# A change to a kernel

A Trainium2 kernel in raw Bass. Each change is traced through the code before it is run; then its result is given, and at the end why.

## The inputs

From the reference program:

~~~python
kernel_name = 'mk_adaln_ffn_d2_seqx_r8_e47c89'
~~~

The reference program's inputs, by name, type and shape:

~~~text
x: float32 [32, 32, 256]
itok_B_0_7: int32 [32]
fside_8xS_0: float32 [8, 32]
L0_cond_weights: float32 [8, 32, 32]
L0_ffn_gate_w: float32 [32, 256]
L0_ffn_w11: float32 [32, 128, 256]
L0_ffn_w33: float32 [32, 128, 256]
L0_ffn_w22: float32 [32, 256, 128]
L0_ffn_sw1: float32 [256, 256]
L0_ffn_sw2: float32 [256, 256]
L0_ffn_sw3: float32 [256, 256]
L1_cond_weights: float32 [8, 32, 32]
L1_ffn_w_up: float32 [512, 256]
L1_ffn_w_down: float32 [256, 512]
~~~

## The kernel

This version passes the check below. Parts that the changes do not touch are left out, as marked.

~~~python
from contextlib import ExitStack
import numpy as np
import concourse.bass as bass
from concourse import mybir
P = 128
B, S, D = 32, 32, 256
N = B * S
NT = N // P
NPAIR = NT // 2
BPT = P // S
KD = D // P
SUBJ = 8
E, INTER = 32, 128
GROUPS, TOPK_G, TOPK = 8, 4, 6
ROUTE_SCALE = 2.5
SHARED = 2
EA = E + SHARED
# ... lines 18 to 24 stand in the diff
HOT = 4
UP = 512
KU = UP // P
QMAX = 127.0
EPS = 1e-5
MAGIC = 12582912.0
# ... lines 31 to 33 left out
I32 = mybir.dt.int32
ALU = mybir.AluOpType
ACT = mybir.ActivationFunctionType
AX = mybir.AxisListType
C_ID = 0
C_HAD = C_ID + P
C_LOWER = C_HAD + 3 * P
# ... lines 41 to 44 left out
def build(nc, x, subj_rows, bias, gate, experts, cond, w_up, w_down, consts, out, xf_dram, y_dram):
    ctx = ExitStack()
    with ctx:
        def sb(name, shape, dt=F32):
            return ctx.enter_context(nc.sbuf_tensor(name, shape, dt))
        def sem(name):
            return ctx.enter_context(nc.semaphore(name))
        ps = ctx.enter_context(nc.psum_tensor("ps", [P, 8, 512], F32))
        X = sb("X", [P, NT, D])
        cst = sb("cst", [P, C_END])
        ident, had, lower = (cst[:, c:c + P] for c in (C_ID, C_HAD, C_LOWER))
# ... lines 56 to 58 left out
        token = cst[:, C_TOKEN:C_TOKEN + NT]
        identb = sb("identb", [P, P], BF16)
        lowerb = sb("lowerb", [P, P], BF16)
        onesb = sb("onesb", [P, P], BF16)
# ... lines 63 to 68 stand in the diff
        subj_mask = sb("subj_mask", [P, NT, SUBJ])
        bias_s = sb("bias_s", [P, SUBJ])
        bias_t = sb("bias_t", [P, NT, SUBJ])
# ... lines 72 to 75 left out
        gate_s = sb("gate_s", [P, KD, E])
        rows_area = sb("rows_area", [P, NT * D])
        rows = rows_area[:, :].rearrange("p (i d) -> p i d", i=NT)
        xcT = rows_area[:, :].rearrange("p (a n) -> p a n", a=KD)
        xT_area = sb("xT_area", [P, NT * D])
        xT = xT_area[:, :].rearrange("p (k n) -> p k n", k=KD)
        scores = sb("scores", [P, NT, E])
# ... lines 83 to 86 left out
        smask = sb("smask", [P, NT, E])
        stop8 = sb("stop8", [P, NT, 8])
        srep = sb("srep", [P, NT, E])
        chosen = sb("chosen", [P, NT, E], BF16)
        wsum = sb("wsum", [P, NT])
        wrec = sb("wrec", [P, NT])
# ... lines 93 to 143 stand in the diff
        q2t = wc_area[:, :].rearrange("p (t c) -> p t c", t=2)
        tern = sb("tern", [P, 2, KD * UP], BF16)
        amax1, m1, qs1, f1, fsq, guard2, amax2, m2, qs2, f2 = (
            sb(n, [P, NT]) for n in "amax1 m1 qs1 f1 fsq guard2 amax2 m2 qs2 f2".split())
        def named(names):
            return [sem(name) for name in names.split()]
# ... lines 150 to 163 stand in the diff
        qs1_ready, q1t_ready, q1_ready, q1T_psum, q1T_ready = named("qs1_ready q1t_ready q1_ready q1T_psum q1T_ready")
# ... lines 165 to 178 stand in the diff
            sp.dma_start(subj[:, :], subj_rows).then_inc(small_in, 16)
            sp.dma_start(bias_s[:, :], bias).then_inc(small_in, 16)
            sp.dma_start(cond_w[:, :, :, :], cond).then_inc(small_in, 16)
            sp.dma_start(X[:, :, :], x).then_inc(x_in, 16)
            sp.dma_start(gate_s[:, :, :], gate).then_inc(gate_in, 16)
            sp.dma_start(W[:, E:EA, :], experts[E:EA].rearrange("e p c -> p e c")).then_inc(sw_in, 16)
            def load_experts(e):
                sp.dma_start(W[:, e:e + WCHUNK, :], experts[e:e + WCHUNK].rearrange("e p c -> p e c")).then_inc(w_in, 16)
# ... lines 187 to 208 stand in the diff
            sp.wait_ge(out_done, 16 * NT)
        @block.gpsimd
        def _(pool):
# ... lines 212 to 252 stand in the diff
        def _(pe):
            T = nc.tensor
            pe.wait_ge(x_in, 16)
            for i in range(NT):
                pe.wait_ge(cond_ready, i // 2 + 1)
                T.matmul(halfbank(i // 2)[:, i % 2, :], cond_bd[:, 0, i, :], X[:, i, :], start=True, stop=True).then_inc(rows_psum, 1)
            pe.wait_ge(filled, 1)
            for q in range(NPAIR):
# ... lines 261 to 263 left out
                for t in range(2):
                    for k in range(KD):
                        at = k * 256 + t * P
                        mm = T.transpose(ps[:, 4 + q % 2, at:at + P], rows[:, 2 * q + t, k * P:(k + 1) * P], ident)
                mm.then_inc(xT_psum, 1)
            pe.wait_ge(gate_in, 16)
            for i in range(NT):
                pe.wait_ge(xT_ready, i // 2 + 1)
                for k in range(KD):
                    mm = T.matmul(ps[:, 7, i * E:(i + 1) * E], xT[:, k, i * P:(i + 1) * P], gate_s[:, k, :],
# ... lines 274 to 283 left out
            def sh_down(s):
# ... lines 285 to 289 left out
                for t in range(2):
                    mm = T.matmul(halfbank(q)[:, t, :], h[:, s % 2, t, :], W[:, e, 512:512 + D],
                                  start=False, stop=(e == EA - 1), skip_group_check=True)
                mm.then_inc(sy, 1)
            def ranks():
                pe.wait_ge(chosen_ready, 1)
                T.matmul(ps[:, 7, 256:512], lowerb[:, :], chosen[:, :, :].rearrange("p i e -> p (i e)"), start=True, stop=False)
                for j in range(NT - 1):
                    mm = T.matmul(ps[:, 7, 256 + (j + 1) * E:512].rearrange("p (i e) -> p i e", e=E), onesb[:, :],
                                  chosen[:, j, :].unsqueeze(1).broadcast_to([P, NT - 1 - j, E]),
                                  start=False, stop=(j == NT - 2))
                for j in range(NT):
                    mm = T.matmul(ps[:, 7, 0:E], onesb[:, :], chosen[:, j, :], start=(j == 0), stop=(j == NT - 1))
                mm.then_inc(rank_psum, 1)
            def tile_experts():
                pe.wait_ge(tile_e_ready, 1)
                pe.wait_ge(place_ready, 1)
                T.matmul(ps[0:1, 7, 64:64 + TILES], tile_e[:, :], ident[:, 0:TILES], start=True, stop=True).then_inc(tile_e_psum, 1)
            def invert(i):
                pe.wait_ge(token_tile_ready, i + 1)
                pe.wait_ge(expert_ready, 1)
                for k in range(TOPK):
# ... lines 312 to 317 stand in the diff
            sh_down(0)
            ranks()
            sh_gate_up(2)
# ... lines 321 to 327 left out
            sh_down(3)
            invert(2)
            invert(3)
# ... lines 331 to 342 stand in the diff
                        mm = T.transpose(ps[:, u % 2, at:at + P], xg[:, u % UNROLL, t, k * P:(k + 1) * P], ident)
                mm.then_inc(xa_psum, 1)
            def gate_up(s0, u, n=2):
                pe.wait_ge(w_now_ready, s0 + (u + 1))
                pe.wait_ge(xgT_ready, s0 + (u + 1))
                for t in range(n):
                    for c in range(2):
                        for k in range(KD):
                            at = k * 256 + c * INTER
                            mm = T.matmul(halfbank(2 + u % 2)[:, t, c * P:(c + 1) * P], w_now[:, u % 2, t, at:at + INTER],
                                          xgT[:, u % 2, t, k, :], start=(k == 0), stop=(k == KD - 1))
                mm.then_inc(gu_ready, 1)
            def down(es, s0, u, n=2, first=False):
                pe.wait_ge(h_ready, s0 + (u + 1))
                if not first:
                    pe.wait_ge(y_copied, s0 + (u - 1))
                for t, e in enumerate(es[2 * u:2 * u + n]):
                    mm = T.matmul(halfbank(6 + u % 2)[:, t, :], h[:, u % 2, t, :],
                                  W[:, bass.ds(e, 1), 512:512 + D], start=True, stop=True)
                mm.then_inc(y_psum, 1)
            def round_(s0, first=False, last=False):
                es = experts_of(mybir.EngineType.PE, s0, UNROLL)
                for u in range(UNROLL):
                    if not last or u + 2 < UNROLL:
                        turn_in(s0, u + 2, tiles_in(u + 2, last))
                    if not last or u + 1 < UNROLL:
                        gate_up(s0, u + 1, tiles_in(u + 1, last))
                    down(es, s0, u, tiles_in(u, last), first and u < 2)
            pe.wait_ge(slots_ready, 1)
            pe.wait_ge(base_ready, 2)
            turn_in(0, 0)
            turn_in(0, 1)
# ... lines 375 to 396 stand in the diff
                    mm = T.matmul(ps[:, 0, a * P:(a + 1) * P], X[:, i, a * P:(a + 1) * P], cond_bd[:, 1, i, :],
                                  start=True, stop=True)
                mm.then_inc(xc_psum, 1)
            def hadamard1(i):
# ... lines 401 to 403 left out
                for a in range(KD):
                    mm = T.matmul(ps[:, 1, 0:D], xcT[:, a, i * P:(i + 1) * P], had_rows[a], start=(a == 0), stop=(a == KD - 1))
                mm.then_inc(hd_psum, 1)
            def turn1(i):
                pe.wait_ge(q1_ready, i + 1)
                for k in range(KD):
                    mm = T.transpose(ps[:, 1, k * P:(k + 1) * P], q1t[:, i, k * P:(k + 1) * P], ident)
                mm.then_inc(q1T_psum, 1)
            def up(i):
                pe.wait_ge(q1T_ready, i + 1)
                if i == 0:
                    pe.wait_ge(tern_ready, 1)
                if i >= 2:
                    pe.wait_ge(r_ready, i - 1)
                for m in range(KU):
                    for k in range(KD):
                        mm = T.matmul(ps[:, 2 + i % 2, m * P:(m + 1) * P], tern[:, 0, k * UP + m * P:k * UP + (m + 1) * P],
                                      q1T[:, k, i * P:(i + 1) * P], start=(k == 0), stop=(k == KD - 1))
                mm.then_inc(up_psum, 1)
            def hadamard2(i):
# ... lines 424 to 426 left out
                for a in range(KU):
                    mm = T.matmul(ps[:, 4 + i % 2, a * P:(a + 1) * P], r4[i % 2][:, a, :], had, start=True, stop=True)
                mm.then_inc(f_psum, 1)
            def turn2(i):
                pe.wait_ge(q2_ready, i + 1)
                for a in range(KU):
                    mm = T.transpose(ps[:, 4 + i % 2, a * P:(a + 1) * P], q2t[:, i % 2, a * P:(a + 1) * P], ident)
                mm.then_inc(q2T_psum, 1)
            def down2(i):
                pe.wait_ge(q2T_ready, i + 1)
                if i >= 1:
                    pe.wait_ge(final_ready, i)
                for a in range(KU):
# ... lines 440 to 450 stand in the diff
        def _(act):
            A = nc.scalar
            for i in range(NT):
                act.wait_ge(rows_psum, i // 2 * 2 + 2)
                A.activation(rows[:, i, :], halfbank(i // 2)[:, i % 2, :], ACT.Identity, bias=bias_row[:, i:i + 1]
                             ).then_inc(rows_ready, 1)
            act.wait_ge(logits_psum, 1)
            A.activation(scores[:, :, :].rearrange("p i e -> p (i e)"), ps[:, 7, 0:NT * E], ACT.Sigmoid).then_inc(scores_ready, 1)
            def sh_silu(s):
                act.wait_ge(sgu, s + 1)
                A.activation(sg[:, s % 2, :, :].rearrange(flat2), halfbank(4 + s % 2)[:, 0, :], ACT.Silu).then_inc(ssg, 1)
            def base(q):
                act.wait_ge(sy, SH - NPAIR + q + 1)
                A.copy(X[:, 2 * q:2 * q + 2, :].rearrange(flat2), ps[:, q, :]).then_inc(base_ready, 1)
            def scale_tile(i):
                act.wait_ge(hot_ready, i + 1)
                if i >= HOT:
                    act.wait_ge(hot_used, i + 1 - HOT)
                A.activation(token_tile[:, i % HOT, :, :], hot_tile[:, i % HOT, :, :], ACT.Copy, scale=token[:, i:i + 1]
                             ).then_inc(token_tile_ready, 1)
# ... lines 471 to 483 left out
            def copy_w(es, s0, u, n=2):
                if not isinstance(s0, int) or s0 + u >= 2:
                    act.wait_ge(gu_ready, s0 + (u - 1))
                for t, e in enumerate(es[:n]):
                    ins = A.copy(w_now[:, u % 2, t, :], W[:, bass.ds(e, 1), 0:KD * 2 * INTER].rearrange("p a c -> p (a c)"))
                ins.then_inc(w_now_ready, 1)
            act.wait_ge(expert_ready, 1)
            es = experts_of(mybir.EngineType.Activation, 0, 2)
            act.wait_ge(w_in, 16 * (E // WCHUNK))
            copy_w(es, 0, 0)
            base(NPAIR - 1)
            def copy_in(s0, u, n=2):
                act.wait_ge(xa_psum, s0 + (u + 1))
                A.copy(xgT_area[:, u % 2 * 512:u % 2 * 512 + n * D], ps[:, u % 2, 0:n * D]).then_inc(xgT_ready, 1)
            def silu(s0, u, n=2):
                act.wait_ge(gu_ready, s0 + (u + 1))
                A.activation(sg[:, u % 2, 0:n, :], halfbank(2 + u % 2)[:, 0:n, 0:INTER], ACT.Silu).then_inc(sg_ready, 1)
            def round_(s0, last=False):
                es = experts_of(mybir.EngineType.Activation, s0 + 2, UNROLL - 2 if last else UNROLL)
                for u in range(UNROLL):
                    if not last or u + 2 < UNROLL:
                        copy_in(s0, u + 2, tiles_in(u + 2, last))
                        copy_w(es[2 * u:], s0, u + 2, tiles_in(u + 2, last))
                    if not last or u + 1 < UNROLL:
                        silu(s0, u + 1, tiles_in(u + 1, last))
            copy_in(0, 0)
# ... lines 510 to 532 stand in the diff
                act.wait_ge(qs1_ready, i + 1)
                A.activation(q1t[:, i, :], ps[:, 1, 0:D], ACT.Identity, bias=magic[:, :], scale=qs1[:, i:i + 1]
                             ).then_inc(q1t_ready, 1)
            def copy_q1(i):
                act.wait_ge(q1T_psum, i + 1)
                A.activation(q1T[:, :, i * P:(i + 1) * P], ps[:, 1, 0:D].rearrange("p (k n) -> p k n", k=KD), ACT.Identity,
                             bias=neg_magic[:, :]).then_inc(q1T_ready, 1)
            def squared_relu(i):
# ... lines 541 to 543 left out
                A.activation(r[i % 2], ps[:, 2 + i % 2, :].rearrange("p (m n) -> p m n", m=KU), ACT.Relu).then_inc(r_ready, 1)
                act.wait_ge(r_ready, i + 1)
                A.activation(r2[i % 2], r[i % 2], ACT.Square).then_inc(r2_ready, 1)
            def round2(i):
# ... lines 548 to 550 left out
                A.activation(q2t[:, i % 2, :], ps[:, 4 + i % 2, :], ACT.Identity, bias=magic[:, :], scale=qs2[:, i:i + 1]
                             ).then_inc(q2t_ready, 1)
            def copy_q2(i):
                act.wait_ge(q2T_psum, i + 1)
                if i >= 2:
                    act.wait_ge(d_psum, i - 1)
# ... lines 557 to 563 stand in the diff
        def _(v):
            chained = [0]
            def link(ins):
                chained[0] += 1
                ins.then_inc(dve_chain, 1)
                v.wait_ge(dve_chain, chained[0])
            V = nc.vector
            def bc(ap, dims, shape):
                for d in dims:
                    ap = ap.unsqueeze(d)
                return ap.broadcast_to(shape)
# ... lines 575 to 581 left out
            def spread(area):
                return area[:, :].rearrange("p (i n s) -> p i n s", i=NT, n=SUBJ)
            def condition(layer, cond_t, i0, n):
                at = slice(i0, i0 + n)
                link(V.tensor_tensor(cond_t[:, at, :, :], bc(cond_w[:, layer, :, :], [1], [P, n, SUBJ, S]),
                                     bc(subj_mask[:, at, :], [3], [P, n, SUBJ, S]), ALU.mult))
                link(V.tensor_reduce(cond_sel[:, layer, at, :], cond_t[:, at, :, :].rearrange("p i n s -> p i s n"), AX.X, ALU.add))
                V.tensor_tensor(cond_bd[:, layer, at, :].rearrange("p i (j s) -> p i j s", j=BPT),
                                bc(cond_sel[:, layer, at, :], [2], [P, n, BPT, S]),
                                bc(bc(diag, [1], [P, n, BPT]), [3], [P, n, BPT, S]), ALU.mult).then_inc(cond_ready, 1)
# ... lines 592 to 618 left out
            for i in range(NT):
                ins = V.max(stop8[:, i, :], smask[:, i, :])
            link(ins)
            link(V.memset(stop8[:, :, TOPK:], -1.0))
            for i in range(NT):
                ins = V.match_replace(srep[:, i, :], stop8[:, i, :], smask[:, i, :], -2.0)
            link(ins)
            link(V.tensor_scalar(smask[:, :, :], smask[:, :, :], 0.0, None, ALU.is_ge))
            V.scalar_tensor_tensor(chosen[:, :, :], srep[:, :, :], 0.0, smask[:, :, :], ALU.is_lt, ALU.mult).then_inc(chosen_ready, 1)
            v.wait_ge(chosen_ready, 1)
            sh_mul(1)
            v.wait_ge(rank_psum, 1)
            link(V.tensor_scalar(tiles_of[:, :], ps[:, 7, 0:E], 1.0 / P, 0.5 - 0.5 / P, ALU.mult, ALU.add))
            link(V.tensor_scalar(tiles_of[:, :], tiles_of[:, :], MAGIC, MAGIC, ALU.add, ALU.subtract))
            link(V.tensor_tensor_scan(tiles_end[:, :], ones[:, 0:E], tiles_of[:, :], 0.0, ALU.mult, ALU.add))
            link(V.tensor_tensor(tiles_from[:, :], tiles_end[:, :], tiles_of[:, :], ALU.subtract))
# ... lines 635 to 655 stand in the diff
            def one_hot(i):
                if i >= HOT:
                    v.wait_ge(hot_used, i + 1 - HOT)
# ... lines 659 to 727 stand in the diff
                link(V.tensor_reduce(amax1[:, at], ps[:, 1, 0:D], AX.X, ALU.max, apply_absolute_value=True))
                link(V.tensor_scalar(m1[:, at], amax1[:, at], EPS * float(D) ** 0.5, 1.0 / QMAX, ALU.max, ALU.mult))
                V.reciprocal(qs1[:, at], m1[:, at]).then_inc(qs1_ready, 1)
            def clip1(i):
                v.wait_ge(q1t_ready, i + 1)
                V.tensor_scalar(q1t[:, i, :], q1t[:, i, :], MAGIC + QMAX, MAGIC - QMAX, ALU.min, ALU.max).then_inc(q1_ready, 1)
            def factors1(i):
# ... lines 735 to 739 left out
            def mix(i):
# ... lines 741 to 747 left out
                V.tensor_tensor(c[:, 1, :, :], b[:, 0, :, :], b[:, 1, :, :], ALU.subtract).then_inc(mixed_ready, 1)
            def stats2(i):
# ... lines 750 to 752 left out
                link(V.scalar_tensor_tensor(m2[:, at], amax2[:, at], 1.0 / QMAX, guard2[:, at], ALU.mult, ALU.max))
                V.reciprocal(qs2[:, at], m2[:, at]).then_inc(qs2_ready, 1)
                V.scalar_tensor_tensor(f2[:, at], m2[:, at], w_tot[:, 1:2], fsq[:, at], ALU.mult, ALU.mult)
            def clip2(i):
                v.wait_ge(q2t_ready, i + 1)
                q = q2t[:, i % 2, :]
                V.tensor_scalar(q, q, MAGIC + QMAX, MAGIC - QMAX, ALU.min, ALU.max).then_inc(q2_ready, 1)
            def final(i):
# ... lines 761 to 767 stand in the diff
    m = np.ones((1, 1), np.float32)
    while m.shape[0] < n:
        m = np.block([[m, m], [m, -m]])
    return m
def constants():
    c = np.zeros((P, C_END), np.float32)
# ... lines 774 to 780 left out
def kernel(**inputs):
# ... lines 782 to 797 left out
    arrays = {
# ... lines 799 to 804 left out
        "w_up": inward(a["L1_ffn_w_up"]).reshape(P, KD * UP),
        "w_down": a["L1_ffn_w_down"].T.reshape(KU, P, D).transpose(1, 0, 2).reshape(P, KU * D),
        "consts": constants(),
    }
    arrays = {k: np.ascontiguousarray(v) for k, v in arrays.items()}
# ... lines 810 to 816 stand in the diff
    return res.results[0]["out_0"].reshape(B, S, D)
~~~

## The check

Each version is built for the chip and then run in the instruction-level simulator with its race detector on. The run must end, and the outputs must be finite and agree with the reference within bounds. A version can fail by a data race, a semaphore race, a deadlock, NaN or inf, wrong values, a read of memory that it has not written, or a refusal by the build. The simulator fills memory that was never written with NaN and refuses most reads of bytes that still belong to an earlier tile.

## Change 1, to the kernel above

~~~diff
--- before.py
+++ after.py
@@ -18,7 +18,10 @@
 WCOLS = KD * 2 * INTER + D
 TILES_MAX = N * TOPK // P + E - 1
 TILES = -(-TILES_MAX // 8) * 8
-UNROLL = 4
+UNROLL = 8
+YR = 4
+EARLY = 4
+ROW = D + E
 STEPS = TILES // 2
 ROUNDS = STEPS // UNROLL
 LAST_TILES = TILES_MAX - 2 * (STEPS - 1)
@@ -63,6 +66,7 @@
         ones = sb("ones", [P, P])
         iota_k = sb("iota_k", [P, P, TOPK], F16)
         magic = sb("magic", [P, 1])
+        zeros = sb("zeros", [P, D])
         neg_magic = sb("neg_magic", [P, 1])
         subj = sb("subj", [P, NT], I32)
         subj_f = sb("subj_f", [P, NT])
@@ -93,51 +97,48 @@
         tiles_of = sb("tiles_of", [P, E])
         tiles_end = sb("tiles_end", [P, E])
         tiles_from = sb("tiles_from", [P, E])
+        slots_from = sb("slots_from", [P, E])
         begun = sb("begun", [P, E])
         tile_e = sb("tile_e", [P, 1])
         expert_of = sb("expert_of", [1, TILES], I32)
-        turnover = srep
         place = sb("place", [P, NT, E])
         place8 = sb("place8", [P, NT, 8])
         part8 = sb("part8", [P, NT, 8], F16)
         tile8 = sb("tile8", [P, NT, 8], F16)
         turn8 = sb("turn8", [P, NT, 8])
         fetch = sb("fetch", [P, NT, 8], I32)
-        weight = sb("weight", [P, NT, TOPK])
         slot_token = sb("slot_token", [P, TILES], I32)
-        now = sb("now", [P, UNROLL, 2], I32)
+        tile_max = sb("tile_max", [P, 8])
+        late = sb("late", [8, 1])
+        mark_f = sb("mark_f", [1, 8])
+        mark = sb("mark", [1, 8], I32)
         W = sb("W", [P, EA, WCOLS])
         wflat = W[:, :, :].rearrange("p e c -> p (e c)")
-        YG, NR = NT * TOPK * D, UP
-        yg = wflat[:, 0:YG].rearrange("p (i k d) -> p i k d", i=NT, k=TOPK)
-        r, r2, r3, r4 = ([wflat[:, YG + n * NR:YG + (n + 1) * NR].rearrange("p (m n) -> p m n", m=KU) for n in (2 * m, 2 * m + 1)]
+        NR = UP
+        r, r2, r3, r4 = ([wflat[:, n * NR:(n + 1) * NR].rearrange("p (m n) -> p m n", m=KU) for n in (2 * m, 2 * m + 1)]
                          for m in range(4))
-        DG = YG + 8 * NR
-        diag_w = wflat[:, DG:DG + NT * TOPK * P].rearrange("p (i k c) -> p i k c", i=NT, k=TOPK)
         sg = sb("sg", [P, 2, 2, INTER])
         h = sb("h", [P, 2, 2, P])
-        xg_area = sb("xg_area", [P, UNROLL * 2 * D])
+        xg_area = sb("xg_area", [P, UNROLL * 2 * ROW])
         xg = xg_area[:, :].rearrange("p (u t d) -> p u t d", u=UNROLL, t=2)
         xgT_area = sb("xgT_area", [P, 2 * 512])
         xgT = xgT_area[:, :].rearrange("p (u t k n) -> p u t k n", u=2, t=2, k=KD)
         q1T = xgT_area[:, :].bitcast(BF16).rearrange("p (k n) -> p k n", k=KD)
-        y_area = sb("y_area", [P, UNROLL * 2 * D])
-        yv = y_area[:, :].rearrange("p (u c) -> p u c", u=UNROLL)
-        match = rows_area[:, 0:NT * TOPK * E].rearrange("p (i k e) -> p i k e", i=NT, k=TOPK)
+        y_area = sb("y_area", [P, YR * 2 * D])
+        yv = y_area[:, :].rearrange("p (u c) -> p u c", u=YR)
         hot_row = y_area[:, 0:HOT * TOPK * P // 2].bitcast(F16).rearrange("p (r c k) -> p r c k", r=HOT, k=TOPK)
         HT = HOT * TOPK * TILES // 2
         hot_tile, token_tile = (xg_area[:, n * HT:(n + 1) * HT].bitcast(F16).rearrange("p (r c k) -> p r c k", r=HOT, k=TOPK)
                                 for n in range(2))
-        wq_area = sb("wq_area", [P, 2048])
-        up_s, down_s = wq_area[:, 0:1024], wq_area[:, 1024:2048]
-        q1t = wq_area[:, :].rearrange("p (i d) -> p i d", i=NT)
+        up_s, down_s = xT_area[:, 0:1024], xT_area[:, 1024:2048]
+        q1t = xT_area[:, :].rearrange("p (i d) -> p i d", i=NT)
         w_abs = sb("w_abs", [P, 2])
         w_tot = sb("w_tot", [P, 2])
         w_inv = sb("w_inv", [P, 2])
         w_up_scaled = sb("w_up_scaled", [P, 1])
         wt_area = sb("wt_area", [P, 2048])
         w_now = wt_area[:, :].rearrange("p (u t c) -> p u t c", u=2, t=2)
-        w_t = wt_area[:, :].rearrange("p (n c) -> p n c", n=2)
+        w_t = rows_area[:, :].rearrange("p (n c) -> p n c", n=2)
         q2T = wt_area[:, 0:512].bitcast(BF16).rearrange("p (t a n) -> p t a n", t=2, a=KU)
         wc_area = sb("wc_area", [P, 1024])
         w_c = wc_area[:, :].bitcast(BF16).rearrange("p (n c) -> p n c", n=2)
@@ -150,14 +151,14 @@
         cst_in, small_in, x_in, gate_in, wq_in, sw_in, w_in, xf_out, out_done = named(
             "cst_in small_in x_in gate_in wq_in sw_in w_in xf_out out_done")
         xg_in = named(" ".join(f"xg_in{u}" for u in range(UNROLL)))
-        y_out = named(" ".join(f"y_out{u}" for u in range(UNROLL)))
-        yg_in = [named(" ".join(f"yg_in{i}_{k}" for k in range(TOPK))) for i in range(NT)]
+        y_out = named(" ".join(f"y_out{u}" for u in range(YR)))
+        added = named(" ".join(f"added{i}" for i in range(NT)))
         filled, cond_ready, rows_psum, rows_ready, xT_psum, xT_ready, logits_psum, scores_ready = named(
             "filled cond_ready rows_psum rows_ready xT_psum xT_ready logits_psum scores_ready")
         w_abs_ready, w_tot_psum, w_inv_ready, w_t_ready, tern_ready = named("w_abs_ready w_tot_psum w_inv_ready w_t_ready tern_ready")
         sgu, ssg, sh, sy = named("sh_gu_ready sh_sg_ready sh_h_ready sh_y_done")
-        base_ready, chosen_ready, rank_psum, place_ready, tile_e_ready, tile_e_psum, expert_ready, tile8_ready, token_tile_ready, hot_ready, hot_used, now_ready, now_seen, slots_ready = named(
-            "base_ready chosen_ready rank_psum place_ready tile_e_ready tile_e_psum expert_ready tile8_ready token_tile_ready hot_ready hot_used now_ready now_seen slots_ready")
+        base_ready, chosen_ready, rank_psum, place_ready, tile_e_ready, tile_e_psum, expert_ready, tile8_ready, token_tile_ready, hot_ready, hot_used, slots_ready = named(
+            "base_ready chosen_ready rank_psum place_ready tile_e_ready tile_e_psum expert_ready tile8_ready token_tile_ready hot_ready hot_used slots_ready")
         xa_psum, xgT_ready, gu_ready, sg_ready, h_ready, w_now_ready, y_psum, y_copied = named(
             "xa_psum xgT_ready gu_ready sg_ready h_ready w_now_ready y_psum y_copied")
         fetch_ready, xc_psum, xcT_ready, hd_psum = named("fetch_ready xc_psum xcT_ready hd_psum")
@@ -165,14 +166,16 @@
         up_psum, r_ready, r2_ready, mixed_ready, f_psum = named("up_psum r_ready r2_ready mixed_ready f_psum")
         qs2_ready, q2t_ready, q2_ready, q2T_psum, q2T_ready, d_psum, final_ready = named(
             "qs2_ready q2t_ready q2_ready q2T_psum q2T_ready d_psum final_ready")
-        match_ready, weight_ready, diag_w_ready, sums_psum, x_ready = named("match_ready weight_ready diag_w_ready sums_psum x_ready")
+        zeroed, blank, cw_ready, cw_out, tile_max_ready, late_psum, late_ready, mark_psum, mark_ready = named(
+            "zeroed blank cw_ready cw_out tile_max_ready late_psum late_ready mark_psum mark_ready")
         dve_chain = sem("dve_chain")
         block = ctx.enter_context(nc.Block())
         SH = SHARED * NPAIR
-        AHEAD = 3
         WCHUNK = 4
         W_FIRST = 2 * WCHUNK
         flat2 = "p t c -> p (t c)"
+        def tiles_in(u, last):
+            return LAST_TILES if last and u == UNROLL - 1 else 2
         @block.sync
         def _(sp):
             sp.dma_start(cst[:, :], consts).then_inc(cst_in, 16)
@@ -187,22 +190,30 @@
             for e in range(0, W_FIRST, WCHUNK):
                 load_experts(e)
             sp.wait_ge(rows_ready, NT)
-            sp.dma_start(xf_dram.rearrange("(i p) d -> p i d", p=P), rows).then_inc(xf_out, 16)
+            xf_tiles = xf_dram.rearrange("(i p) d -> p i d", p=P)
+            sp.dma_start(xf_tiles[:, :, 0:D], rows).then_inc(xf_out, 16)
             for e in range(W_FIRST, E, WCHUNK):
                 load_experts(e)
-            def store(s0, u, s):
-                sp.wait_ge(y_copied, s0 + (u + 1))
-                sp.dma_start(y_rows[:, s, :], yv[:, u, :]).then_inc(y_out[u], 16)
-            y_rows = y_dram.rearrange("(p s t) d -> p s (t d)", p=P, t=2)
+            sp.wait_ge(zeroed, 1)
+            sp.dma_start(y_dram.rearrange("(c p) d -> p c d", p=P)[:, TILES - 2 * UNROLL:, :],
+                         zeros[:, :].unsqueeze(1).broadcast_to([P, 2 * UNROLL, D])).then_inc(blank, 16)
+            sp.wait_ge(cw_ready, 1)
+            sp.dma_start(xf_tiles[:, :, D:ROW], scores[:, :, :]).then_inc(cw_out, 16)
+            y_rows = y_dram.rearrange("(s t p) d -> p s t d", p=P, t=2)
             for u in range(UNROLL):
-                store(0, u, u)
-            sp.dma_start(up_s, w_up).then_inc(wq_in, 16)
-            sp.dma_start(down_s, w_down).then_inc(wq_in, 16)
+                sp.wait_ge(y_copied, u + 1)
+                sp.dma_start(y_rows[:, u, :, :], yv[:, u % YR, :].rearrange("p (t d) -> p t d", t=2)).then_inc(y_out[u % YR], 16)
+                if u == 0:
+                    sp.wait_ge(sgu, SH)
+                    sp.dma_start(up_s, w_up).then_inc(wq_in, 16)
+                    sp.dma_start(down_s, w_down).then_inc(wq_in, 16)
+            sp.wait_ge(blank, 16)
             with sp.Fori(1, ROUNDS) as it:
                 for u in range(UNROLL):
                     sp.wait_ge(y_copied, it * UNROLL + (u + 1))
-                    sp.dma_start(y_rows[:, bass.ds(it * UNROLL + u, 1), :].rearrange("p a c -> p (a c)"), yv[:, u, :]
-                                 ).then_inc(y_out[u], 16)
+                    sp.dma_start(y_rows[:, bass.ds(it * UNROLL + u, 1), :, :].rearrange("p a t d -> p (a t) d"),
+                                 yv[:, u % YR, :].rearrange("p (t d) -> p t d", t=2)
+                                 ).then_inc(y_out[u % YR], 16)
             for i in range(NT):
                 sp.wait_ge(final_ready, i + 1)
                 sp.dma_start(out[i], X[:, i, :]).then_inc(out_done, 16)
@@ -212,41 +223,57 @@
             nc.gpsimd.memset(ones[:, :], 1.0)
             nc.gpsimd.memset(onesb[:, :], 1.0)
             nc.gpsimd.memset(magic[:, :], MAGIC)
+            nc.gpsimd.memset(zeros[:, :], 0.0).then_inc(zeroed, 1)
             nc.gpsimd.memset(neg_magic[:, :], -MAGIC)
             nc.gpsimd.memset(gmax[:, :, GROUPS:], -1.0)
             pool.wait_ge(cst_in, 16)
             nc.gpsimd.tensor_copy(identb[:, :], ident)
             nc.gpsimd.tensor_copy(lowerb[:, :], lower)
             nc.gpsimd.tensor_copy(iota_k[:, :, :], iota.unsqueeze(2).broadcast_to([P, P, TOPK])).then_inc(filled, 1)
-            def gather(s0, u):
-                nc.gpsimd.tensor_copy(now[:, u, :], slot_token[:, bass.ds(s0 * 2 + 2 * u, 2)]).then_inc(now_ready, 1)
-                pool.wait_ge(now_ready, s0 + (u + 1))
-                pool.sem_inc(now_seen, 1)
-                for t in range(2):
-                    nc.gpsimd.indirect_dma_start(xg[:, u, t, :], None, xf_dram,
-                                                 bass.IndirectOffsetOnAxis(now[:, u, t:t + 1], 0)).then_inc(xg_in[u], 16)
+            def gather(s):
+                for t in range(tiles_in(s % UNROLL, s == STEPS - 1)):
+                    nc.gpsimd.indirect_dma_start(xg[:, s % UNROLL, t, :], None, xf_dram,
+                                                 bass.IndirectOffsetOnAxis(slot_token[:, 2 * s + t:2 * s + t + 1], 0)
+                                                 ).then_inc(xg_in[s % UNROLL], 16)
             pool.wait_ge(xf_out, 16)
+            pool.wait_ge(cw_out, 16)
             pool.wait_ge(slots_ready, 1)
-            for u in range(UNROLL):
-                gather(0, u)
-            with pool.Fori(1, ROUNDS) as it:
-                for u in range(UNROLL):
-                    pool.wait_ge(xa_psum, it * UNROLL + (u + 1 - UNROLL))
-                    gather(it * UNROLL, u)
+            for s in range(STEPS):
+                if s >= UNROLL:
+                    pool.wait_ge(y_copied, s + 1 - UNROLL)
+                gather(s)
+            def add_rows(i, k):
+                if k:
+                    pool.wait_ge(added[i], 16 * k)
+                nc.gpsimd.indirect_dma_start(X[:, i, :], None, y_dram,
+                                             bass.IndirectOffsetOnAxis(fetch[:, i, TOPK - 1 - k:TOPK - k], 0),
+                                             compute_op=ALU.add).then_inc(added[i], 16)
             pool.wait_ge(fetch_ready, 1)
-            for u in range(UNROLL):
-                pool.wait_ge(y_out[u], 16 * ROUNDS)
-            for i in range(NT):
-                for k in range(TOPK):
-                    nc.gpsimd.indirect_dma_start(yg[:, i, k, :], None, y_dram,
-                                                 bass.IndirectOffsetOnAxis(fetch[:, i, k:k + 1], 0)).then_inc(yg_in[i][k], 16)
+            pool.wait_ge(mark_ready, 1)
+            for u in range(YR):
+                pool.wait_ge(y_out[u], 16 * (STEPS - UNROLL) // YR)
+            for k in range(EARLY):
+                stored = pool.value_load(mark[0:1, TOPK - 1 - k:TOPK - k], min_val=16, max_val=16 * STEPS // YR)
+                if k == 0:
+                    pool.wait_ge(base_ready, NPAIR)
+                else:
+                    pool.wait_ge(added[0], 16 * k)
+                for u in range(YR):
+                    pool.wait_ge(y_out[u], stored)
+                for i in range(NT):
+                    add_rows(i, k)
+            for u in range(YR):
+                pool.wait_ge(y_out[u], 16 * STEPS // YR)
+            for j in range(NT + 2):
+                if j < NT:
+                    add_rows(j, EARLY)
+                if j >= 2:
+                    add_rows(j - 2, EARLY + 1)
         def experts_of(engine, s0, steps):
             _, es = nc.values_load_multi_w_load_instructions(
                 expert_of[0:1, bass.ds(s0 * 2, 2 * steps)], engines=[engine], min_val=0, max_val=E - 1,
                 skip_runtime_bounds_check_because="the row counts experts that end and is capped at E - 1")
             return es
-        def tiles_in(u, last):
-            return LAST_TILES if last and u == UNROLL - 1 else 2
         def halfbank(b):
             return ps[:, b, :].rearrange("p (t c) -> p t c", t=2)
         @block.tensor
@@ -312,6 +339,12 @@
                     mm = T.matmul(ps[:, 7, 160:160 + TILES], hot_row[:, i % HOT, :, k], token_tile[:, i % HOT, :, k],
                                   start=(i == 0 and k == 0), stop=(i == NT - 1 and k == TOPK - 1))
                 mm.then_inc(hot_used, 1)
+            def latest():
+                pe.wait_ge(tile_max_ready, 1)
+                T.transpose(ps[0:8, 6, 0:P], tile_max[:, :], ident).then_inc(late_psum, 1)
+            def latest_row():
+                pe.wait_ge(late_ready, 1)
+                T.matmul(ps[0:1, 6, P:P + 8], late[:, :], ident[0:8, 0:8], start=True, stop=True).then_inc(mark_psum, 1)
             pe.wait_ge(sw_in, 16)
             sh_gate_up(0)
             sh_gate_up(1)
@@ -331,12 +364,14 @@
             sh_gate_up(5)
             for i in range(4, NT):
                 invert(i)
+            latest()
             for s in range(4, SH):
                 sh_down(s)
                 if s + 2 < SH:
                     sh_gate_up(s + 2)
+            latest_row()
             def turn_in(s0, u, n=2):
-                pe.wait_ge(xg_in[u % UNROLL], s0 * (32 // UNROLL) + 32 * (u // UNROLL + 1))
+                pe.wait_ge(xg_in[u % UNROLL], s0 * (32 // UNROLL) + 32 * (u // UNROLL) + 16 * n)
                 for t in range(n):
                     for k in range(KD):
                         at = (2 * t + k) * P
@@ -375,22 +410,17 @@
             pe.wait_ge(w_in, 16 * (E // WCHUNK))
             pe.wait_ge(base_ready, NPAIR)
             gate_up(0, 0)
+            pe.wait_ge(mark_ready, 1)
             round_(0, first=True)
+            pe.wait_ge(w_abs_ready, 1)
+            T.matmul(ps[:, 5, 0:2], ones[:, :], w_abs[:, :], start=True, stop=True).then_inc(w_tot_psum, 1)
             with pe.Fori(1, ROUNDS - 1) as it:
                 round_(it * UNROLL)
             round_(STEPS - UNROLL, last=True)
-            def sums(i):
-                if i >= 1:
-                    pe.wait_ge(x_ready, i)
-                pe.wait_ge(diag_w_ready, i + 1)
-                for k in range(TOPK):
-                    pe.wait_ge(yg_in[i][k], 16)
-                    mm = T.matmul(ps[:, 6, 0:D], diag_w[:, i, k, :], yg[:, i, k, :], start=(k == 0), stop=(k == TOPK - 1))
-                mm.then_inc(sums_psum, 1)
             def condition1(i):
-                pe.wait_ge(x_ready, i + 1)
+                pe.wait_ge(added[i], 16 * TOPK)
                 if i == 0:
-                    pe.wait_ge(cond_ready, NPAIR + 1)
+                    pe.wait_ge(cond_ready, NPAIR + NPAIR)
                 else:
                     pe.wait_ge(xcT_ready, i)
                 for a in range(KD):
@@ -440,11 +470,9 @@
                     mm = T.matmul(ps[:, 7, 0:D], q2T[:, i % 2, a, :], tern[:, 1, a * D:(a + 1) * D],
                                   start=(a == 0), stop=(a == KU - 1))
                 mm.then_inc(d_psum, 1)
-            pe.wait_ge(w_abs_ready, 1)
-            T.matmul(ps[:, 5, 0:2], ones[:, :], w_abs[:, :], start=True, stop=True).then_inc(w_tot_psum, 1)
             pe.wait_ge(y_copied, STEPS)
             for j in range(NT + 4):
-                for step, lag in ((sums, 0), (down2, 4), (turn1, 1), (hadamard2, 2), (condition1, 0), (up, 1), (hadamard1, 0), (turn2, 3)):
+                for step, lag in ((down2, 4), (turn1, 1), (hadamard2, 2), (condition1, 0), (up, 1), (hadamard1, 0), (turn2, 3)):
                     if 0 <= j - lag < NT:
                         step(j - lag)
         @block.scalar
@@ -510,23 +538,17 @@
             copy_w(es[2:], 0, 1)
             copy_in(0, 1)
             silu(0, 0)
-            with act.Fori(0, ROUNDS - 1) as it:
-                round_(it * UNROLL)
-            round_(STEPS - UNROLL, last=True)
-            def diagonals(i):
-                for k in range(TOPK):
-                    ins = A.activation(diag_w[:, i, k, :], ident, ACT.Identity, scale=weight[:, i, k:k + 1])
-                ins.then_inc(diag_w_ready, 1)
-            act.wait_ge(weight_ready, 1)
-            act.wait_ge(y_psum, STEPS)
-            diagonals(0)
+            round_(0)
             act.wait_ge(w_inv_ready, 1)
             for n, w in enumerate((up_s, down_s)):
                 ins = A.activation(w_t[:, n, :], w, ACT.Identity, bias=magic[:, :], scale=w_inv[:, n:n + 1])
             ins.then_inc(w_t_ready, 1)
-            for i in range(1, AHEAD):
-                diagonals(i)
+            with act.Fori(1, ROUNDS - 1) as it:
+                round_(it * UNROLL)
+            round_(STEPS - UNROLL, last=True)
             def copy_xc(i):
+                if i == 0:
+                    act.wait_ge(tern_ready, 1)
                 act.wait_ge(xc_psum, i + 1)
                 A.copy(xcT[:, :, i * P:(i + 1) * P], ps[:, 0, 0:D].rearrange("p (a n) -> p a n", a=KD)).then_inc(xcT_ready, 1)
             def round1(i):
@@ -557,7 +579,7 @@
                 A.activation(q2T[:, i % 2, :, :], ps[:, 4 + i % 2, :].rearrange("p (a n) -> p a n", a=KU), ACT.Identity,
                              bias=neg_magic[:, :]).then_inc(q2T_ready, 1)
             for j in range(NT + 4):
-                for step, lag in ((copy_q2, 4), (round1, 1), (round2, 3), (copy_q1, 1), (copy_xc, 0), (squared_relu, 1), (diagonals, -AHEAD)):
+                for step, lag in ((copy_q2, 4), (round1, 1), (round2, 3), (copy_q1, 1), (copy_xc, 0), (squared_relu, 1)):
                     if 0 <= j - lag < NT:
                         step(j - lag)
         @block.vector
@@ -635,21 +657,18 @@
             link(V.tensor_scalar(begun[:, :], tiles_end[:, :], token[:, 0:1], None, ALU.is_le))
             V.tensor_reduce(tile_e[:, :], begun[:, :], AX.X, ALU.add).then_inc(tile_e_ready, 1)
             rank = ps[:, 7, 256:512].rearrange("p (i e) -> p i e", e=E)
-            link(V.tensor_scalar(turnover[:, :, :], rank, 1.0 / P, 0.5 / P - 0.5, ALU.mult, ALU.add))
-            link(V.tensor_scalar(turnover[:, :, :], turnover[:, :, :], MAGIC, MAGIC, ALU.add, ALU.subtract))
-            link(V.scalar_tensor_tensor(turnover[:, :, :], turnover[:, :, :], 1.0 - P * TILES,
-                                        bc(tiles_from[:, :], [1], [P, NT, E]), ALU.mult, ALU.add))
-            V.scalar_tensor_tensor(place[:, :, :], rank, float(TILES), turnover[:, :, :], ALU.mult, ALU.add).then_inc(place_ready, 1)
+            link(V.tensor_scalar(slots_from[:, :], tiles_from[:, :], float(P), 1.0, ALU.mult, ALU.add))
+            V.tensor_tensor(place[:, :, :], rank, bc(slots_from[:, :], [1], [P, NT, E]), ALU.add).then_inc(place_ready, 1)
             v.wait_ge(place_ready, 1)
-            link(V.scalar_tensor_tensor(place[:, :, :], place[:, :, :], 1.0, chosen[:, :, :], ALU.add, ALU.mult))
+            link(V.tensor_tensor(place[:, :, :], place[:, :, :], chosen[:, :, :], ALU.mult))
             sh_mul(2)
             for i in range(NT):
                 ins = V.max(place8[:, i, :], place[:, i, :])
             link(ins)
-            link(V.tensor_scalar(turn8[:, :, :], place8[:, :, :], 1.0 / TILES, -0.5 - 0.5 / TILES, ALU.mult, ALU.add))
-            link(V.tensor_scalar(part8[:, :, :], turn8[:, :, :], MAGIC, MAGIC, ALU.add, ALU.subtract))
-            link(V.scalar_tensor_tensor(turn8[:, :, :], part8[:, :, :], -float(TILES), place8[:, :, :], ALU.mult, ALU.add))
-            V.tensor_scalar(tile8[:, :, :], turn8[:, :, :], 1.0, None, ALU.subtract).then_inc(tile8_ready, 1)
+            link(V.tensor_scalar(turn8[:, :, :], place8[:, :, :], 1.0 / P, -0.5 - 0.5 / P, ALU.mult, ALU.add))
+            link(V.tensor_scalar(tile8[:, :, :], turn8[:, :, :], MAGIC, MAGIC, ALU.add, ALU.subtract))
+            link(V.scalar_tensor_tensor(turn8[:, :, :], tile8[:, :, :], -float(P), place8[:, :, :], ALU.mult, ALU.add))
+            V.tensor_scalar(part8[:, :, :], turn8[:, :, :], 1.0, None, ALU.subtract).then_inc(tile8_ready, 1)
             v.wait_ge(tile8_ready, 1)
             v.wait_ge(tile_e_psum, 1)
             V.tensor_scalar(expert_of[:, :], ps[0:1, 7, 64:64 + TILES], float(E - 1), None, ALU.min).then_inc(expert_ready, 1)
@@ -659,69 +678,82 @@
                 V.tensor_tensor(hot_row[:, i % HOT, :, :], iota_k[:, :, :], bc(part8[:, i, 0:TOPK], [1], [P, P, TOPK]), ALU.is_equal)
                 V.tensor_tensor(hot_tile[:, i % HOT, :, :], iota_k[:, 0:TILES, :], bc(tile8[:, i, 0:TOPK], [1], [P, TILES, TOPK]),
                                 ALU.is_equal).then_inc(hot_ready, 1)
+            def weigh():
+                link(V.tensor_tensor(scores[:, :, :], scores[:, :, :], chosen[:, :, :], ALU.mult))
+                link(V.tensor_reduce(wsum[:, :], scores[:, :, :], AX.X, ALU.add))
+                link(V.reciprocal(wrec[:, :], wsum[:, :]))
+                V.scalar_tensor_tensor(scores[:, :, :], scores[:, :, :], ROUTE_SCALE, bc(wrec[:, :], [2], [P, NT, E]),
+                                       ALU.mult, ALU.mult).then_inc(cw_ready, 1)
+                V.tensor_scalar(fetch[:, :, :], place8[:, :, :], 1.0, None, ALU.subtract).then_inc(fetch_ready, 1)
+            def latest():
+                V.tensor_reduce(tile_max[:, :], tile8[:, :, :].rearrange("p i k -> p k i"), AX.X, ALU.max).then_inc(tile_max_ready, 1)
+            def marks():
+                v.wait_ge(mark_psum, 1)
+                link(V.tensor_scalar(mark_f[:, :], ps[0:1, 6, P:P + 8], 1.0 / UNROLL, 0.5 / UNROLL - 0.5, ALU.mult, ALU.add))
+                link(V.tensor_scalar(mark_f[:, :], mark_f[:, :], MAGIC, MAGIC, ALU.add, ALU.subtract))
+                link(V.tensor_scalar(mark_f[:, :], mark_f[:, :], 16.0, 16.0, ALU.mult, ALU.add))
+                V.tensor_scalar(mark[:, :], mark_f[:, :], 16.0, 16.0 * STEPS / YR, ALU.max, ALU.min).then_inc(mark_ready, 1)
             for i in range(NT):
                 one_hot(i)
                 if i in (1, 4):
                     sh_mul(3 + i // 4)
+                if i == 3:
+                    weigh()
+                    latest()
             v.wait_ge(hot_used, NT)
             V.tensor_copy(slot_token[:, :], ps[:, 7, 160:160 + TILES]).then_inc(slots_ready, 1)
             sh_mul(5)
+            v.wait_ge(late_psum, 1)
+            V.tensor_reduce(late[:, :], ps[0:8, 6, 0:P], AX.X, ALU.max).then_inc(late_ready, 1)
             sh_mul(6)
             sh_mul(7)
-            link(V.tensor_tensor(scores[:, :, :], scores[:, :, :], chosen[:, :, :], ALU.mult))
-            link(V.tensor_reduce(wsum[:, :], scores[:, :, :], AX.X, ALU.add))
-            link(V.reciprocal(wrec[:, :], wsum[:, :]))
-            link(V.scalar_tensor_tensor(scores[:, :, :], scores[:, :, :], ROUTE_SCALE, bc(wrec[:, :], [2], [P, NT, E]),
-                                        ALU.mult, ALU.mult))
-            V.tensor_scalar(fetch[:, :, :], place8[:, :, :], 1.0, None, ALU.subtract).then_inc(fetch_ready, 1)
-            def match_places():
-                v.wait_ge(xf_out, 16)
-                each = [P, NT, TOPK, E]
-                V.tensor_tensor(match, bc(place8[:, :, 0:TOPK], [3], each), bc(place[:, :, :], [2], each), ALU.is_equal).then_inc(match_ready, 1)
-            def weigh_places():
-                v.wait_ge(match_ready, 1)
-                V.tensor_tensor(match, match, bc(scores[:, :, :], [2], [P, NT, TOPK, E]), ALU.mult).then_inc(match_ready, 1)
-            def place_weights():
-                v.wait_ge(match_ready, 2)
-                V.tensor_reduce(weight[:, :, :], match, AX.X, ALU.add).then_inc(weight_ready, 1)
+            marks()
             def weight_sums():
                 v.wait_ge(wq_in, 32)
                 V.tensor_reduce(w_abs[:, 0:1], up_s, AX.X, ALU.add, apply_absolute_value=True)
                 V.tensor_reduce(w_abs[:, 1:2], down_s, AX.X, ALU.add, apply_absolute_value=True).then_inc(w_abs_ready, 1)
-            extras = [match_places, weigh_places, place_weights]
+            def weight_scales():
+                v.wait_ge(w_tot_psum, 1)
+                link(V.tensor_scalar(w_tot[:, :], ps[:, 5, 0:2], 1.0 / (UP * D), EPS, ALU.mult, ALU.max))
+                V.reciprocal(w_inv[:, :], w_tot[:, :]).then_inc(w_inv_ready, 1)
+                V.tensor_scalar(w_up_scaled[:, :], w_tot[:, 0:1], float(D) ** -0.5, None, ALU.mult)
+            def ternary():
+                v.wait_ge(w_t_ready, 1)
+                link(V.tensor_scalar(w_c, w_t, MAGIC, 1.0, ALU.subtract, ALU.min))
+                V.tensor_scalar(tern[:, :, :], w_c, -1.0, None, ALU.max).then_inc(tern_ready, 1)
+            def condition1(q):
+                if q == 0:
+                    v.wait_ge(xf_out, 16)
+                condition(1, spread(rows_area), 2 * q, 2)
             def mul(s0, u, n=2):
                 v.wait_ge(sg_ready, s0 + (u + 1))
                 V.tensor_tensor(h[:, u % 2, 0:n, :], sg[:, u % 2, 0:n, :], halfbank(2 + u % 2)[:, 0:n, INTER:], ALU.mult
                                 ).then_inc(h_ready, 1)
-            def copy_y(s0, u, n=2, first=False):
+            def copy_y(es, s0, u, n=2, first=False):
                 v.wait_ge(y_psum, s0 + (u + 1))
-                if not first:
-                    v.wait_ge(y_out[u], s0 * (16 // UNROLL))
-                V.tensor_copy(yv[:, u, 0:n * D], ps[:, 6 + u % 2, 0:n * D]).then_inc(y_copied, 1)
+                if not first or u >= YR:
+                    v.wait_ge(y_out[u % YR], s0 * (16 // YR) + 16 * (u // YR))
+                for t, e in enumerate(es[2 * u:2 * u + n]):
+                    ins = V.tensor_scalar(yv[:, u % YR, t * D:(t + 1) * D], halfbank(6 + u % 2)[:, t, :],
+                                          xg[:, u, t, bass.ds(e + D, 1)], None, ALU.mult)
+                ins.then_inc(y_copied, 1)
             def round_(s0, first=False, last=False):
+                es = experts_of(mybir.EngineType.DVE, s0, UNROLL)
                 for u in range(UNROLL):
                     if not last or u + 1 < UNROLL:
                         mul(s0, u + 1, tiles_in(u + 1, last))
-                    copy_y(s0, u, tiles_in(u, last), first)
-                    if first and u < len(extras):
-                        extras[u]()
+                    copy_y(es, s0, u, tiles_in(u, last), first)
+                    if first and u < NPAIR:
+                        condition1(u)
+                    elif first and u == NPAIR:
+                        weight_sums()
             mul(0, 0)
             round_(0, first=True)
+            weight_scales()
             with v.Fori(1, ROUNDS - 1) as it:
                 round_(it * UNROLL)
+            ternary()
             round_(STEPS - UNROLL, last=True)
-            weight_sums()
-            v.wait_ge(w_tot_psum, 1)
-            link(V.tensor_scalar(w_tot[:, :], ps[:, 5, 0:2], 1.0 / (UP * D), EPS, ALU.mult, ALU.max))
-            V.reciprocal(w_inv[:, :], w_tot[:, :]).then_inc(w_inv_ready, 1)
-            V.tensor_scalar(w_up_scaled[:, :], w_tot[:, 0:1], float(D) ** -0.5, None, ALU.mult)
-            condition(1, spread(rows_area), 0, NT)
-            v.wait_ge(w_t_ready, 1)
-            link(V.tensor_scalar(w_c, w_t, MAGIC, 1.0, ALU.subtract, ALU.min))
-            V.tensor_scalar(tern[:, :, :], w_c, -1.0, None, ALU.max).then_inc(tern_ready, 1)
-            def add(i):
-                v.wait_ge(sums_psum, i + 1)
-                V.tensor_tensor(X[:, i, :], ps[:, 6, 0:D], X[:, i, :], ALU.add).then_inc(x_ready, 1)
             def stats1(i):
                 v.wait_ge(hd_psum, i + 1)
                 at = slice(i, i + 1)
@@ -761,7 +793,7 @@
                 v.wait_ge(d_psum, i + 1)
                 V.scalar_tensor_tensor(X[:, i, :], ps[:, 7, 0:D], f2[:, i:i + 1], X[:, i, :], ALU.mult, ALU.add).then_inc(final_ready, 1)
             for j in range(NT + 4):
-                for step, lag in ((stats1, 1), (mix, 2), (clip1, 1), (add, 0), (clip2, 3), (factors1, 1), (stats2, 2), (final, 4)):
+                for step, lag in ((stats1, 1), (mix, 2), (clip1, 1), (clip2, 3), (factors1, 1), (stats2, 2), (final, 4)):
                     if 0 <= j - lag < NT:
                         step(j - lag)
 def hadamard(n):
@@ -810,7 +842,7 @@
     nc = _bacc.Bacc("TRN2", target_bir_lowering=False, num_devices=1)
     aps = {k: nc.dram_tensor(f"in_{k}", v.shape, mybir.dt.from_np(v.dtype), kind="ExternalInput").ap() for k, v in arrays.items()}
     out = nc.dram_tensor("out_0", (NT, P, D), F32, kind="ExternalOutput").ap()
-    xf_dram = nc.dram_tensor("xf_rows", (N, D), F32).ap()
+    xf_dram = nc.dram_tensor("xf_rows", (N, ROW), F32).ap()
     y_dram = nc.dram_tensor("y_rows", (P * TILES, D), F32).ap()
     build(nc, out=out, xf_dram=xf_dram, y_dram=y_dram, **aps)
     res = _run(nc, [{f"in_{k}": v for k, v in arrays.items()}], core_ids=[0])
~~~

### Trace

1. The diff in order, no judgement yet.
 - Constants: `UNROLL` 4 to 8, new `YR = 4`, `EARLY = 4`, `ROW = D + E`.
 - Buffers: new `zeros`, `slots_from`, `tile_max`, `late`, `mark_f`, `mark`. `xg_area` has 8 slots of 2×288, `y_area` a ring of `YR`. `up_s`, `down_s`, `q1t` move to `xT_area`, `w_t` to `rows_area`, `r..r4` to the front of `wflat`.
 - Semaphores: `yg_in`, `now_*` and the weighting group go. `added`, `zeroed`, `blank`, `cw_*`, `tile_max_ready`, `late_*`, `mark_*` come.
 - SP: `xf_dram` in two column parts, blanking of `y_dram`, stores through the ring, earlier weight loads.
 - Pool: 40 unrolled gathers, then accumulating gathers from `y_dram` into `X`.
 - PE: `latest` and `latest_row` in bank 6, the weight total in bank 5 after round 0, no `sums`.
 - ACT: `w_t` after round 0, no `diagonals`.
 - DVE: new place arithmetic, `weigh`, `marks`, weighted `copy_y`, layer-1 conditioning in round 0.
 - `xf_dram` becomes `(N, ROW)`.

2. Counts. N=1024, NT=8, NPAIR=4, TILES_MAX=48+31=79, TILES=80, STEPS=40, ROUNDS=5, LAST_TILES=79-78=1. Static round 0, loop trips 1 to 3 and the last round at s0=32 cover 40 steps.

3. Gather counts. Slot u gets 32 per round. Step 39 issues one DMA, so slot 7 ends at 4·32+16=144. `s0 * (32 // UNROLL) + 32 * (u // UNROLL) + 16 * n` gives 32 for step 0, 64 for `turn_in(0, 8)`, and 128+16=144 for step 39. These agree.

4. Can a gather overwrite `xg` while it is read? PE transposes it and DVE now reads its weight column. Pool waits `y_copied >= s + 1 - UNROLL`. For s=8 that is 1, incremented by DVE's last read of step 0, which followed `y_psum` and hence PE's transposes. Step 39 waits 32, which is step 31. Closed, and that count never needs the step being gathered, so no cycle arises.

5. Does DVE read gathered weights before they land? `v.wait_ge(y_psum, s0 + (u + 1))` follows PE's down, behind PE's `xg_in` wait. The column is `e + D`, 256 to 287, inside ROW. Those DRAM columns come from `scores` after `cw_ready`, and Pool waits both `xf_out` and `cw_out` before gathering.

6. The y ring. `copy_y` waits `s0*4 + 16*(u//YR)`: step 4 waits 16, step 8 waits 32, step 39 waits 128+16=144. Slot 3 has had nine stores before step 39. SP stores only after `y_copied`, so two stores on one `y_out` never overlap. The Trainium skill's DMA page warns of two in-flight transfers sharing a semaphore; these are serialized. Step 39's store also sends the older second half of slot 3 to tile 79, which is initialized and never fetched.

7. Place arithmetic. `place` is rank + 128·tiles_from + 1. For `128q+r+1` the rounded value is q+(r+0.5)/128-0.5, so it rounds to q for r=0 and r=127. `part8` is r, `tile8` is q, and `fetch` is place-1. `y_rows` is `(s t p)`, hence row (2s+t)·128+p, the same slot number. `hot_row` still uses `part8`, and `hot_tile` still uses `tile8`.

8. The mark. `tile_max` takes the maximum tile over i, `late` over tokens, and the one-column matmul lays out eight values on partition 0. t/8+1/16-1/2 rounds to floor(t/8), giving 16·(floor(t/8)+1). Tile 79 gives 160, the clamp. UNROLL tiles are four steps, one trip of the ring, so all four `y_out` at that count cover every tile needed. The unused columns 6 and 7 clamp to 16. `fetch` and `mark` use the same index `TOPK-1-k`.

9. Is an early add a race with a later store? Pool waits 128 on each `y_out`, covering steps 0 to 31, then `stored`. The rows actually named are stored. Other late rows may still be in flight, but no index names them. Blanking writes tiles 64 to 79, and `sp.wait_ge(blank, 16)` precedes any store there. By address no overlap exists; a detector that counts the whole DRAM tensor as read would object, and the printed lines do not settle that.

10. Accumulates into X. The skill requires a wait between accumulating DMAs on the same bytes. `add_rows` waits `added[i] >= 16*k`, for k=4 64 and for k=5 80. `base_ready` NPAIR precedes the first. PE's `condition1` waits 96 before reading `X`. The final DVE addition comes through that chain. The issuing queue is Pool, as accumulation requires.

11. Aliases. `up_s` loads after `sgu >= SH`, past PE's reads of `xT`. `w_t` overwrites `rows_area` after `w_inv_ready`, which follows DVE's four `condition1` calls; those waited `xf_out`. `copy_xc` waits `tern_ready` before rewriting it. `r` overwrites `W` only after PE passed `y_copied >= STEPS`. `hot_tile` and `token_tile` need 1920 words of 4608, `hot_row` 1536 of 2048; both end before `slots_ready`.

12. PSUM. `latest` and `latest_row` use bank 6. `late_ready` separates DVE's read from the second write, and PE waits `mark_ready` before down uses the bank. Bank 5 is free of the shared experts by the time of `w_abs_ready`. `cond_ready` reaches 4+4=8, the awaited `NPAIR + NPAIR`.

13. Can the new waits cycle? DVE supplies `tile_max` at i=3, PE uses it after `invert(7)`, then DVE's `late`, `sh_mul(6)`, `sh_mul(7)` release PE's `sh_down` and `latest_row`. `weight_sums` needs `wq_in`, gated by the first y copy. PE sends the total after round 0, DVE scales, ACT rounds `w_t`, and DVE reads it only in `ternary`. All move forward.

14. Space. `xg_area` grows 10240 bytes and `zeros` 1024; `wq_area` gives back 8192, with about 200 bytes each way for the small names. Growth is near 3 KiB; the total cannot be formed because allocations are left out. Sixteen expert registers per round replace eight; no page gives a register limit.

15. Weighing. No printed fault survives. The riskiest new access is the early accumulating gather from `y_dram` beside the last stores, closed by `pool.wait_ge(y_out[u], stored)` over every ring slot. Residual risks are whole-tensor treatment of that gather and the unseen space total. The forecast is a pass.

Verdict before the run: it passes the check (chance of passing: 73 in 100).

### Result

The version passed the check.

## Why change 1 passed

A near version failed with a data race:

~~~text
RaceCondition: Single-core race (core 0)
WRITE(rows_area) without proper synchronization with prior op READ(rows_area) which is DVE instruction #256, but this WRITE is only synchronized with DVE instructions through #255.
Prior Instruction I-3756 : DVE TensorScalarPtr wait:S[w_t_ready]>=1 out=[dt.bfloat16@wc_area_set:[[2048, 128], [1, 2048]]] in=[dt.float32@rows_area_set:[[2048, 128], [1, 2048]], 12582912, 1] op0=AluOpType.subtract reverse0=False op1=AluOpType.min reverse1=False apply_transpose=False is_tensor_scalar_addr=False is_scalar_tensor_tensor=False is_tensor_tensor_scan=False negate_second_output=False  update:S[dve_chain]++1
[cut]
~~~

From that version to this one:

~~~diff
--- before.py
+++ after.py
@@ -196,6 +196,6 @@
                 load_experts(e)
             sp.wait_ge(zeroed, 1)
-            half = STEPS // 2
-            sp.dma_start(y_dram.rearrange("(s p) d -> p s d", p=P)[:, TILES // 2:, :], zeros[:, :].unsqueeze(1).broadcast_to([P, TILES // 2, D])).then_inc(blank, 16)
+            sp.dma_start(y_dram.rearrange("(c p) d -> p c d", p=P)[:, TILES - 2 * UNROLL:, :],
+                         zeros[:, :].unsqueeze(1).broadcast_to([P, 2 * UNROLL, D])).then_inc(blank, 16)
             sp.wait_ge(cw_ready, 1)
             sp.dma_start(xf_tiles[:, :, D:ROW], scores[:, :, :]).then_inc(cw_out, 16)
@@ -250,10 +250,13 @@
                                              compute_op=ALU.add).then_inc(added[i], 16)
             pool.wait_ge(fetch_ready, 1)
-            pool.wait_ge(base_ready, NPAIR)
             pool.wait_ge(mark_ready, 1)
             for u in range(YR):
-                pool.wait_ge(y_out[u], 8 * STEPS // YR)
+                pool.wait_ge(y_out[u], 16 * (STEPS - UNROLL) // YR)
             for k in range(EARLY):
                 stored = pool.value_load(mark[0:1, TOPK - 1 - k:TOPK - k], min_val=16, max_val=16 * STEPS // YR)
+                if k == 0:
+                    pool.wait_ge(base_ready, NPAIR)
+                else:
+                    pool.wait_ge(added[0], 16 * k)
                 for u in range(YR):
                     pool.wait_ge(y_out[u], stored)
@@ -545,4 +548,6 @@
             round_(STEPS - UNROLL, last=True)
             def copy_xc(i):
+                if i == 0:
+                    act.wait_ge(tern_ready, 1)
                 act.wait_ge(xc_psum, i + 1)
                 A.copy(xcT[:, :, i * P:(i + 1) * P], ps[:, 0, 0:D].rearrange("p (a n) -> p a n", a=KD)).then_inc(xcT_ready, 1)
@@ -748,6 +753,6 @@
             with v.Fori(1, ROUNDS - 1) as it:
                 round_(it * UNROLL)
+            ternary()
             round_(STEPS - UNROLL, last=True)
-            ternary()
             def stats1(i):
                 v.wait_ge(hd_psum, i + 1)
~~~

After `rows`, `rows_area` has three successive users here: layer-1 conditioning scratch, then `w_t`, then `xcT`. The last handover is the weak one. DVE's `ternary` reads `w_t` on one engine, while in the near version ACT's `copy_xc` rewrote the same bytes after waiting only on PE's `xc_psum`.

In the near version `ternary()` stood after the last round and `copy_xc` did not wait for it. The prior op in the message is the `w_c, w_t` tensor_scalar, with `wait:S[w_t_ready]>=1`, reading `rows_area`. The unnamed writer is likely `copy_xc`. Its order ran through PE's `pe.wait_ge(y_copied, STEPS)`, which reaches DVE's last `copy_y`, likely instruction #255. The read is #256.

This version orders the pair twice. `act.wait_ge(tern_ready, 1)` stands before the first `copy_xc`. `ternary()` now precedes the last round, so the linked read ends before the final `y_copied` increments that PE awaits. Either alone should order the pair (not run). Neither closes a cycle, since `w_t_ready` comes from ACT right after its round 0.

The deciding rule is the message's: a write must be synchronized with the prior read of the same bytes. The Trainium skill likewise says engines run in parallel and synchronize only through semaphores.

On a chip. No chip run of this version is shown, and a pass in the simulator leaves that open.

The trace in hindsight. Step 11 decided it: "`copy_xc` waits `tern_ready` before rewriting it" is the line the near version lacked. It missed the second protection, the moved `ternary()` call together with `pe.wait_ge(y_copied, STEPS)`. Step 15 ranked the Pool gather as riskiest, whereas the shown break was at `rows_area`.



Recounted and holding: waits 64 and 144 for `xg_in`, 144 for the ring at step 39, 128 before the early adds, mark 160 at tile 79, 96 on `added`, growth near 3 KiB.

The pass settles, for the checker, step 9's doubt about whole-tensor treatment of the `y_dram` gather and step 14's doubts about space and registers. Steps 7 and 12 lean partly on left-out lines, for the rank and the shared-expert banks.

To carry over. When a change gives one buffer a new chain of users on different engines, find for each handover the wait that covers the last reader's own instruction. A semaphore raised by an earlier instruction of that reader's engine does not cover it.
